# A change to a kernel

A Trainium2 kernel in Tile. Each change is traced through the code before it is run; then its result is given, and at the end why.

## The inputs

From the reference program:

~~~python
kernel_name = 'mk_adaln_ffn_d1_seqx_r4_637a3e'
_drawn_inputs = setup_inputs
def setup_inputs(seed: int=0):
    np.random.seed(seed)
    _w = jnp.asarray
    def _rec_inputs():
        import jax
        import jax.numpy as jnp
        _rk = jax.random.key(seed)
        x = -0.000125 + 0.9999 * jax.random.normal(jax.random.fold_in(_rk, 1), (32, 64, 256), jnp.float32)
        _lenS = 64 - jax.random.randint(jax.random.fold_in(_rk, 7), (32,), 0, max(1, 64 // 4) + 1, jnp.int32)
        _lenS2 = 64 - jax.random.randint(jax.random.fold_in(_rk, 8), (32,), 0, max(1, 64 // 4) + 1, jnp.int32)
        cond_1024 = jax.random.uniform(jax.random.fold_in(_rk, 11), (32, 256), jnp.float32, 0.0, 0.999927)
        return (x, cond_1024)
    x, cond_1024 = _rec_inputs()
    def _L0_cond_setup():
        import jax, jax.numpy as jnp
        import numpy as np
        DT = 0.001
        key = jax.random.key(seed)
        k1, k2 = jax.random.split(key)
        inputs = jax.random.normal(k1, (16, 512, 256), dtype=jnp.float32)
        initial_state = jax.random.uniform(k2, (16, 256), dtype=jnp.float32)
        return {'inputs': inputs, 'initial_state': initial_state}
    _L0_cond_all = _L0_cond_setup()
    _L0_cond_in = {k: v for k, v in _L0_cond_all.items() if k in ()}
    del _L0_cond_all
    def _L0_ffn_setup():
        import jax, jax.numpy as jnp
        import numpy as np
        HID, FFN, E, K = (256, 1024, 8, 2)
        CAP_FACTOR = 1.25
        key = jax.random.key(seed)
        k1, k2, k3, k4 = jax.random.split(key, 4)
        B, T = (4, 512)
        x = jax.random.normal(k1, (B, T, HID), dtype=jnp.float32)
        router_w = jax.random.normal(k2, (E, HID), dtype=jnp.float32) * 0.02
        w1 = jax.random.normal(k3, (E, HID, FFN), dtype=jnp.float32) * 0.02
        w2 = jax.random.normal(k4, (E, FFN, HID), dtype=jnp.float32) * 0.02
        return {'x': x, 'router_w': router_w, 'w1': w1, 'w2': w2}
    _L0_ffn_all = _L0_ffn_setup()
    _L0_ffn_in = {k: v for k, v in _L0_ffn_all.items() if k in ('router_w', 'w1', 'w2')}
    del _L0_ffn_all
    return {'x': x, 'cond_1024': cond_1024, 'L0_ffn_router_w': _L0_ffn_in['router_w'], 'L0_ffn_w1': _L0_ffn_in['w1'], 'L0_ffn_w2': _L0_ffn_in['w2']}
def setup_inputs(seed=0):
    import zlib
    import numpy as np
    out = dict(_drawn_inputs(seed))
    spreads = {}
    factors = {}
    for name, (base, spread) in spreads.items():
        noise = np.random.default_rng([zlib.crc32(name.encode()), seed]).standard_normal(out[name].shape)
        drawn = base * np.exp(spread * noise) if base else spread * noise
        out[name] = jnp.asarray(drawn.astype(out[name].dtype))
    for name, factor in factors.items():
        out[name] = (out[name] * factor).astype(out[name].dtype)
    return out
~~~

## The kernel

This version passes the check below. Parts that the changes do not touch are left out, as marked.

~~~python
from contextlib import ExitStack
import concourse.bass as bass
import concourse.tile as tile
from concourse import mybir
from concourse._compat import with_exitstack
from concourse.ap import dram_disjoint_views
from concourse.masks import make_identity, make_upper_triangular
F32 = mybir.dt.float32
BF16 = mybir.dt.bfloat16
I32 = mybir.dt.int32
U32 = mybir.dt.uint32
AF = mybir.ActivationFunctionType
ALU = mybir.AluOpType
AX = mybir.AxisListType
PSUM = bass.MemoryType.PSUM
DT = 0.001
INV_DT = 999.99995
TINY = 2.0**-126
CAP_FACTOR = 1.25
def tiles_at_most(N, E, K):
    return (K * N + E * 127) // 128
@with_exitstack
# ... lines 23 to 31 left out
):
    nc = tc.nc
    P = 128
    B, T, H = x.shape
    E, _, FF = w1.shape
    N = B * T
    NB = N // P
    HC = H // P
    FC = FF // P
    WE = HC * FF
    assert WE == FC * H
    of = out.rearrange("b t h -> (b t) h")
    const = ctx.enter_context(tc.tile_pool(name="const", bufs=1))
    wpool = ctx.enter_context(tc.tile_pool(name="weights", bufs=1))
    dram = ctx.enter_context(tc.tile_pool(name="dram", bufs=1, space=bass.MemoryType.DRAM))
    cond_sb = const.tile([B, H], F32, name="cond_sb")
    nc.scalar.dma_start(cond_sb, cond)
    x_sb = const.tile([P, NB, H], F32, name="x_sb")
# ... lines 50 to 52 left out
    rw_sb = const.tile([E, H], F32, name="rw_sb")
    nc.scalar.dma_start(rw_sb, router_w)
    w2_sb = wpool.tile([P, E * WE], F32, name="w2_sb")
# ... lines 56 to 65 left out
    spk_dram = dram.tile([N, H], F32, name="spk_dram")
    y_dram = dram.tile([tiles_at_most(N, E, 2) * P, H], F32, name="y_dram")
    shape = (B, T, H, E, FF)
    bad_i = const.tile([P, 1], I32, name="bad_i")
# ... lines 70 to 78 left out
SB = 32
RE = 32
@with_exitstack
def sparse(ctx, tc, xf, x_sb, cond_sb, rw_sb, w1r, w2_sb, out, bad_i, shape):
    nc = tc.nc
    P = 128
    B, T, H, E, FF = shape
    K = 2
    N = B * T
    NB = N // P
    HC = H // P
    FC = FF // P
    WE = HC * FF
    CAP = max(1, int(CAP_FACTOR * N / E * K))
    JT = NB * SB // P
    BT = NB // JT
    W = 2
    JW = JT // W
    BW = NB // W
    D = P // RE
    Q = E // D
    FAR = 4096.0
    assert E * H <= FAR
    FEW = 2.0**100
    UP = 128.0
    TOP = 512.0
    sc = ctx.enter_context(tc.tile_pool(name="sc", bufs=1))
# ... lines 106 to 110 left out
    warm = sc.tile([P, 4], F32, name="warm")
    nc.vector.memset(warm, 0.0)
    nc.scalar.activation(warm, warm, AF.Sqrt)
    zero = sc.tile([P, 1], F32, name="zero")
    nc.vector.memset(zero, 0.0)
    busy = sc.tile([P, 512], BF16, name="busy")
    nc.vector.memset(busy, 0.0)
    selc = sc.tile([3 * B, B], BF16, name="selc")
    selt = sc.tile([3 * B, B, T], BF16, name="selt")
    nc.gpsimd.memset(selc, 0.0)
    def diagonal(ap, base, value):
        nc.gpsimd.affine_select(
            out=ap,
            in_=ap,
            compare_op=ALU.not_equal,
            fill=value,
            base=base,
            pattern=[[-1, ap.shape[1]]],
            channel_multiplier=1,
        )
    def iota(out, pattern, base=0, channel_multiplier=0):
        nc.gpsimd.iota(
            out,
            pattern=pattern,
            base=base,
            channel_multiplier=channel_multiplier,
            allow_small_or_imprecise_dtypes=True,
        )
    for c in range(3):
        diagonal(selc[c * B : (c + 1) * B, :], 0, 1.0)
    trib = sc.tile([P, P], F32, name="trib")
# ... lines 142 to 147 left out
    hid = sc.tile([P, HC], I32, name="hid")
    nc.gpsimd.iota(hid, pattern=[[P, HC]], base=0, channel_multiplier=1)
    hsq = sc.tile([P, HC], I32, name="hsq")
    hlo = sc.tile([P, HC], I32, name="hlo")
    hhi = sc.tile([P, HC], I32, name="hhi")
    nc.gpsimd.tensor_tensor(hsq, hid, hid, ALU.mult)
    C = E + 2
    rwc = sc.tile([P, HC, 3, C + 2], BF16, name="rwc")
    dm = sc.tile([P, P], BF16, name="dm")
# ... lines 157 to 161 left out
    tri = sc.tile([P, P], BF16, name="tri")
    make_upper_triangular(nc, tri)
    tri_up = sc.tile([P, P], BF16, name="tri_up")
    tri_next = sc.tile([P, P], BF16, name="tri_next")
# ... lines 166 to 173 left out
    iota_s = sc.tile([P, SB, BT], BF16, name="iota_s")
    iota(iota_s, [[1, SB], [0, BT]], base=1 + int(UP))
    ident = sc.tile([P, P], F32, name="ident")
    make_identity(nc, ident)
    turn_r = sc.tile([P, SB, BT], F32, name="turn_r")
    iota(turn_r, [[1, SB], [SB, BT]])
    block_r = sc.tile([1, SB, BT], F32, name="block_r")
    iota(block_r, [[0, SB], [1, BT]])
    one = sc.tile([1, 1], F32, name="one")
# ... lines 183 to 186 left out
    bias = sc.tile([P, C], BF16, name="bias")
    nc.gpsimd.memset(bias, 0.0)
    nc.gpsimd.memset(bias[0:1, E : E + 2], FEW)
    ones = sc.tile([P, P], BF16, name="ones")
    nc.gpsimd.memset(ones, 1.0)
    turn = sc.tile([P, 2], F32, name="turn")
    trs = sc.tile([P, P], BF16, name="trs")
    top = sc.tile([P, P], BF16, name="top")
    nc.gpsimd.memset(top, 0.0)
    diagonal(top, 0, TOP)
    iota_r = sc.tile([P, RE, JW], F32, name="iota_r")
    iota(iota_r, [[1, RE], [0, JW]], base=1 + int(TOP))
    info = sc.tile([P, JT, 4], BF16, name="info")
    nc.gpsimd.memset(info[:, :, 2], 1.0)
    w1_row = sc.tile([P, Q, 2], F32, name="w1_row")
    for d in range(D):
        iota(w1_row[d * RE : (d + 1) * RE], [[D * H, Q], [int(FAR), 2]], base=d * H)
    rwt = sc.tile([P, HC, E], F32, name="rwt")
    rtmp = sc.tile([P, HC, E], F32, name="rtmp")
    def pieces(eng, out3, of, tmp):
        eng.tensor_copy(out3[0], of)
        eng.tensor_tensor(tmp, of, out3[0], ALU.subtract)
        eng.tensor_copy(out3[1], tmp)
        eng.tensor_tensor(tmp, tmp, out3[1], ALU.subtract)
        eng.tensor_copy(out3[2], tmp)
    def bc(ap, n):
        return ap.unsqueeze(2).to_broadcast([P, ap.shape[1], n])
    gp = ctx.enter_context(tc.tile_pool(name="gp", bufs=1))
    w1g = gp.tile([P, W, Q, 2, FF], F32, name="w1g")
    def clear(w, q):
        nc.scalar.copy(w1g[:, w, q, 1, :], zero[:, 0:1].to_broadcast([P, FF]))
    big = ctx.enter_context(tc.tile_pool(name="big", bufs=1))
    work = ctx.enter_context(tc.tile_pool(name="work", bufs=6))
    fw = ctx.enter_context(tc.tile_pool(name="fw", bufs=2))
    psum = ctx.enter_context(tc.tile_pool(name="psum", bufs=1, space=PSUM))
    wide = [psum.tile([P, 512], F32, name=f"wide{i}") for i in range(4)]
    mid = [psum.tile([P, 512], F32, name=f"mid{i}") for i in range(2)]
    small = [psum.tile([P, 512], F32, name=f"small{w}") for w in range(W)]
    used = {}
    def few(bank, cols):
        used[id(bank)] = used.get(id(bank), 0) + cols
        return bank[:, 512 - used[id(bank)] : 512 - used[id(bank)] + cols]
    tell = nc.tensor.matmul
    spun = [0]
    def spin(n, cols=512):
        for _ in range(n):
            spun[0] += 1
            nc.tensor.matmul(wide[spun[0] % 2][:, :cols], busy[:, :P], busy[:, :cols], start=True, stop=True)
    con = big.tile([3 * B, H], BF16, name="con")
    ctmp = big.tile([B, H], F32, name="ctmp")
    ge = big.tile([P, NB, H], BF16, name="ge")
    sums = big.tile([P, NB], BF16, name="sums")
    nb = P // T
    def state(i):
        return wide[i % 4][:, :H]
    rels = [None] * NB
    def steps(i, n=1):
        rel = work.tile([P, n, H], F32, name=f"rel{n}")
        nc.scalar.activation(rel, x_sb[:, i : i + n, :], AF.Relu, scale=DT)
        for r in range(n):
            rels[i + r] = rel[:, r, :]
    def summed_up(i):
        nc.tensor.matmul(state(i), trib, rels[i], start=True, stop=False)
    def begun(i):
        nc.tensor.matmul(
            state(i),
            selt[:, i * nb : (i + 1) * nb, :].rearrange("p b t -> p (b t)"),
            con,
            start=False,
            stop=True,
        )
    def floor(i):
        nc.vector.tensor_scalar(
            ge[:, i, :], state(i), 1.0, None, ALU.is_ge, ALU.add, accum_out=sums[:, i : i + 1]
        )
    sel = big.tile([P, JT, SB, BT], BF16, name="sel")
    nxt = big.tile([P, JT, SB, BT], BF16, name="nxt")
    seld = big.tile([P, JT, SB, BT], BF16, name="seld")
    spt = big.tile([P, JT, HC, P], BF16, name="spt")
    best = big.tile([P, JT, 8], F32, name="best")
    oh = big.tile([P, W, E, JW], BF16, name="oh")
    valid = big.tile([P, JT], BF16, name="valid")
    sq = big.tile([P, JT], F32, name="sq")
    root = big.tile([P, JT], F32, name="root")
    gap = big.tile([P, JT], F32, name="gap")
    rk_w, lg_w, tok_w = [None] * W, [None] * W, [None] * W
    NH = 3
    cum = [None] * NH
    hit = [big.tile([P, Q, D, RE, JW], BF16, name=f"hit{n}") for n in range(NH)]
    more = big.tile([P, E, JW], BF16, name="more")
    most = big.tile([P, JW], F32, name="most")
    over = big.tile([P, JW], BF16, name="over")
    far = big.tile([P, W, Q], F32, name="far")
    idx = [
        [[big.tile([P, 1], U32, name=f"idx{w}{q}{k}") for k in range(2)] for q in range(Q)] for w in range(W)
    ]
    def slots_to_rows(n, q, j):
        return hit[n][:, q, :, :, j].rearrange("p d r -> p (d r)")
    def tiles(n):
        return range(JW) if n < 2 else range(JW, JT)
    members = ((0,), (1, 2))
    def strike(n, q):
        nc.vector.tensor_tensor(
            hit[n][:, q],
            cum[n][:, q * D : (q + 1) * D, :].unsqueeze(2).to_broadcast([P, D, RE, JW]),
            iota_r.unsqueeze(1).to_broadcast([P, D, RE, JW]),
            ALU.is_equal,
        )
    def chain(w, between):
        bs, js = slice(w * BW, (w + 1) * BW), slice(w * JW, (w + 1) * JW)
# ... lines 297 to 299 left out
        live = big.tile([P, BW], BF16, name=f"live{w}")
# ... lines 301 to 307 left out
        for j in range(JW):
            t = w * JW + j
            for n, out in enumerate((sel, nxt)):
                nc.vector.tensor_tensor(
                    out[:, t],
                    rk[:, n, j, :].unsqueeze(1).to_broadcast([P, SB, BT]),
                    iota_s,
                    ALU.is_equal,
                )
            nc.vector.tensor_tensor(seld[:, t], sel[:, t], nxt[:, t], ALU.subtract)
            sp = mid[j][:, : HC * P].rearrange("p (c s q) -> p c s q", c=HC, q=BT)
            for c in range(HC):
                for q in range(BT):
                    nc.tensor.matmul(
                        sp[:, c, :, q],
                        ge[:, t * BT + q, c * P : (c + 1) * P],
                        seld[:, t, :, q],
                        start=True,
                        stop=True,
                    )
        for j in range(JW):
            copy = nc.vector.tensor_copy if j == 0 else nc.scalar.copy
            copy(spt[:, w * JW + j].rearrange("p c s -> p (c s)"), mid[j][:, : HC * P])
        between("spikes")
        ps = few(other_bank, JW * C).rearrange("p (j c) -> p j c", c=C)
        pv = few(mid[0], JW * 2).rearrange("p (j c) -> p j c", c=2)
        lg_w[w] = ps
        for j in range(JW):
            tell(ps[:, j], ones, bias, start=True, stop=False)
            for c in range(HC):
                for n in range(3):
                    k = E if n else C
                    tell(
                        ps[:, j, :k],
                        spt[:, w * JW + j, c, :],
                        rwc[:, c, n, :k],
                        start=False,
                        stop=(c, n) == (HC - 1, 2),
                    )
            for c in range(HC):
                for n in range(2):
                    tell(
                        pv[:, j, n:],
                        spt[:, w * JW + j, c, :],
# ... lines 352 to 356 left out
        s1 = pv[:, :, 0]
        nc.scalar.activation(sq[:, js], s1, AF.Square)
        for j in range(JW):
            nc.vector.max(out=best[:, w * JW + j, :], in_=ps[:, j])
        nc.vector.tensor_tensor(
            oh[:, w].rearrange("p e j -> p j e"), ps[:, :, :E], bc(best[:, js, K - 1], E), ALU.is_ge
        )
        for n in members[w]:
            src = more if n == 1 else oh[:, w]
            before = ((more, 0), (more, 1), (oh[:, 1], 0)) if w else ((oh[:, 0], 0),)
            if n == 1:
                before = before[:1]
            cum[n] = few(one_bank, E * JW).rearrange("p (e j) -> p e j", j=JW)
            flat = cum[n].rearrange("p e j -> p (e j)")
            tell(flat, trs, src.rearrange("p e j -> p (e j)"), start=True, stop=False)
            tell(flat, top, src.rearrange("p e j -> p (e j)"), start=False, stop=False)
            for i, (of, j) in enumerate(before):
                last = i == len(before) - 1
                if n == 2 and of is more:
                    tell(
                        cum[n], ones, of[:, :, j : j + 1].to_broadcast([P, E, JW]), start=False, stop=last
                    )
                else:
                    tell(cum[n][:, :, 1], ones, of[:, :, j], start=False, stop=last)
        nc.vector.tensor_tensor(root[:, js], pv[:, :, 1], sq[:, js], ALU.subtract)
        nc.scalar.activation(root[:, js], root[:, js], AF.Relu)
        nc.scalar.activation(root[:, js], root[:, js], AF.Sqrt, scale=0.25)
        between("places")
        nc.vector.tensor_scalar(info[:, js, 3], ps[:, :, E], -2.0 * FEW, None, ALU.is_le)
        strike(members[w][-1], 0)
        nc.vector.scalar_tensor_tensor(info[:, js, 0], s1, 0.5, root[:, js], ALU.mult, ALU.add)
        if w:
            strike(members[w][0], 0)
        nc.vector.tensor_tensor(info[:, js, 1], s1, info[:, js, 0], ALU.subtract)
        ri = few(mid[1], Q * 4).rearrange("p (q c) -> p q c", c=4)
        want = [(n, j) for n in members[w] for j in range(JW)]
        for q in range(Q):
            for s in (slice(0, 1), slice(1, 4)):
                for n, j in want:
                    tell(
                        ri[:, q, s],
                        slots_to_rows(n, q, j),
# ... lines 399 to 412 left out
            for k in range(2):
                nc.gpsimd.indirect_dma_start(
                    out=w1g[:, w, q, k, :],
                    out_offset=None,
                    in_=w1r,
                    in_offset=bass.IndirectOffsetOnAxis(ap=idx[w][q][k], axis=0),
                    bounds_check=E * H - 1,
                    oob_is_err=False,
                )
            between(f"rows{q}")
    place = sc.tile([P, 1], BF16, name="place")
    iota(place, [[1, 1]], channel_multiplier=1)
    blk_j = sc.tile([P, JT], F32, name="blk_j")
    iota(blk_j, [[BT, JT]])
    iota_p = sc.tile([P, P], BF16, name="iota_p")
    iota(iota_p, [[1, P]], base=1)
    iota_o = sc.tile([P, P], F32, name="iota_o")
    iota(iota_o, [[1, P]], base=1)
    own = sc.tile([P, D], F32, name="own")
# ... lines 432 to 434 left out
    what = sc.tile([P, JT, 3], BF16, name="what")
    nc.gpsimd.memset(what[:, :, 2], 1.0)
    xlim = sc.tile([P, 1], F32, name="xlim")
    nc.gpsimd.memset(xlim, -0.9 / (T * DT))
    flag = sc.tile([P, 10], BF16, name="flag")
    nc.gpsimd.memset(flag, 0.0)
    blk = sc.tile([P, JT], F32, name="blk")
    tok1 = sc.tile([P, JT], F32, name="tok1")
    spin(6)
    pieces(nc.vector, [con[c * B : (c + 1) * B, :] for c in range(3)], cond_sb, ctmp)
    for i, n in ((0, 1), (1, 1), (2, 1), (3, 1), (4, 1), (5, 1), (6, 1), (7, 1)):
        steps(i, n)
    for i in range(3):
        summed_up(i)
    for i in range(3):
        begun(i)
        floor(i)
    for i in range(3, BW):
        summed_up(i)
        begun(i)
        floor(i)
# ... lines 456 to 458 left out
        if i == 5:
            nc.vector.tensor_copy(rwc[:, :, 0, C + 1], hhi)
            nc.vector.tensor_copy(rwc[:, :, 1, C + 1], hlo)
    clear(0, 0)
    tp = few(small[1], HC * E).rearrange("p (c e) -> p c e", e=E)
    for c in range(HC):
        nc.tensor.transpose(tp[:, c, :], rw_sb[:, c * P : (c + 1) * P], ident[:E, :E])
# ... lines 466 to 468 left out
    pieces(nc.gpsimd, [rwc[:, :, c, :E] for c in range(3)], rwt, rtmp)
    def second_states(at):
        if at == "live":
            tb = few(small[1], 2)
            tell(tb[:, 0:1], turn_r[0:1].rearrange("p s q -> p (s q)"), one, start=True, stop=True)
            tell(tb[:, 1:2], block_r.rearrange("p s q -> p (s q)"), one, start=True, stop=True)
            nc.scalar.copy(turn, tb)
            clear(0, 1)
            nc.gpsimd.tensor_scalar(trs, turn_r.rearrange("p s q -> p (s q)"), turn[:, 0:1], None, ALU.is_ge)
            nc.gpsimd.tensor_scalar(blk, blk_j, turn[:, 1:2], None, ALU.add)
            nc.gpsimd.tensor_copy(what[:, :, 1], blk)
            nc.gpsimd.tensor_scalar(tok1, blk, float(P), 1.0, ALU.mult, ALU.add)
            for i in (12, 14):
                steps(i, 2)
            summed_up(8)
        if at == "ranks":
            begun(8)
            summed_up(9)
            begun(9)
        if at == "spikes":
            floor(8)
            summed_up(10)
            begun(10)
        if at == "logits":
            summed_up(11)
            begun(11)
        if at == "places":
            summed_up(12)
            begun(12)
        if at == "rows0":
            floor(9)
        if at == "rows1":
            for i in range(10, NB):
                floor(i)
                if i + 3 < NB:
                    summed_up(i + 3)
                    begun(i + 3)
    def others(at):
        if at == "live":
            nc.vector.tensor_reduce(most, cum[0].rearrange("p e j -> p j e"), AX.X, ALU.max)
            nc.vector.tensor_scalar(over, most, TOP + RE, None, ALU.is_gt)
            nc.vector.tensor_tensor(more, oh[:, 0], over.unsqueeze(1).to_broadcast([P, E, JW]), ALU.mult)
        if at in ("ranks", "spikes", "logits", "places"):
            spin(1, 256)
    chain(0, second_states)
    clear(1, 0)
    clear(1, 1)
    chain(1, others)
    nc.scalar.activation(warm, zero[:, 0:1].to_broadcast([P, 4]), AF.Exp)
    spin(8)
    for w in range(W):
        js = slice(w * JW, (w + 1) * JW)
        nc.vector.tensor_tensor(gap[:, js], best[:, js, 1], best[:, js, 0], ALU.subtract)
        nc.vector.tensor_scalar(valid[:, js], lg_w[w][:, :, E], 0.0, None, ALU.is_lt)
        tok_w[w] = few(small[w], JW)
        for j in range(JW):
            tell(
                tok_w[w][:, j : j + 1],
                sel[:, w * JW + j].rearrange("p s q -> p (s q)"),
                place,
                start=True,
                stop=True,
            )
    g0 = big.tile([P, JT], F32, name="g0")
    g1 = big.tile([P, JT], F32, name="g1")
    nc.scalar.activation(g1, gap, AF.Exp)
    nc.scalar.activation(warm, zero[:, 0:1].to_broadcast([P, 4]), AF.Gelu)
    member = [big.tile([P, JW], BF16, name="member0"), big.tile([P, JT], BF16, name="member1")]
    spot = [big.tile([P, JW], BF16, name="spot0"), big.tile([P, JT], BF16, name="spot1")]
    nc.vector.tensor_tensor(member[0], valid[:, :JW], over, ALU.subtract)
    nc.vector.tensor_copy(member[1][:, :JW], over)
    nc.vector.tensor_copy(member[1][:, JW:], valid[:, JW:])
    at = [None] * W
    for w in range(W):
        n = (w + 1) * JW
        at[w] = few(small[w], n)
        tell(at[w], tri, member[w], start=True, stop=False)
        for j in range(n - 1):
            tell(
                at[w][:, j + 1 :],
                ones,
                member[w][:, j : j + 1].to_broadcast([P, n - 1 - j]),
                start=False,
                stop=j == n - 2,
            )
    ohk = big.tile([P, K, JT, E], BF16, name="ohk")
    for w in range(W):
        js = slice(w * JW, (w + 1) * JW)
        nc.vector.tensor_tensor(ohk[:, 0, js], lg_w[w][:, :, :E], bc(best[:, js, 0], E), ALU.is_equal)
    ohj = [oh[:, w].rearrange("p e j -> p j e") for w in range(W)]
    for w in range(W):
        js = slice(w * JW, (w + 1) * JW)
        nc.vector.tensor_tensor(ohk[:, 0, js], ohk[:, 0, js], ohj[w], ALU.mult)
    for w in range(W):
        js = slice(w * JW, (w + 1) * JW)
        nc.vector.tensor_tensor(ohk[:, 1, js], ohj[w], ohk[:, 0, js], ALU.subtract)
    cc = big.tile([P, K, JT], BF16, name="cc")
    for k in range(K):
        nc.vector.tensor_tensor(cc[:, k, :], ohk[:, k, :, k], valid, ALU.subtract)
    cp = few(small[0], K * JT).rearrange("p (k j) -> p k j", k=K)
    tell(cp.rearrange("p k j -> p (k j)"), trs, cc.rearrange("p k j -> p (k j)"), start=True, stop=False)
    for j in range(JT - 1):
        tell(cp[:, :, j + 1 :], ones, bc(cc[:, :, j], JT - 1 - j), start=False, stop=j == JT - 2)
    for w in range(W):
        nc.vector.tensor_tensor(spot[w], at[w], member[w], ALU.mult)
        js = slice(w * JW, (w + 1) * JW)
        nc.vector.tensor_copy(what[:, js, 0], tok_w[w])
    nc.vector.tensor_scalar(g0, g1, 1.0, None, ALU.add)
    nc.vector.tensor_tensor(tok1, tok1, what[:, :, 0], ALU.add)
    nc.vector.reciprocal(g0, g0)
    pos = big.tile([P, K, JT], F32, name="pos")
    nc.vector.tensor_tensor(pos, cp, tok1.unsqueeze(1).to_broadcast([P, K, JT]), ALU.add)
    nc.vector.tensor_tensor(g1, g1, g0, ALU.mult)
    g = big.tile([P, K, JT, E], F32, name="g")
    gsum = big.tile([P, JT, E], F32, name="gsum")
    gpc = big.tile([P, JT, E, 3], BF16, name="gpc")
    def gated():
        for k, gk in enumerate((g0, g1)):
            nc.vector.tensor_tensor(g[:, k], ohk[:, k], bc(gk, E), ALU.mult)
        for k in range(K):
            nc.vector.scalar_tensor_tensor(
                g[:, k, :, k], pos[:, k, :], float(CAP), g[:, k, :, k], ALU.is_le, ALU.mult
            )
        nc.vector.tensor_tensor(gsum, g[:, 0], g[:, 1], ALU.add)
        pieces(nc.vector, [gpc[:, :, :, c] for c in range(3)], gsum, g[:, 0])
    gate = big.tile([P, W, Q], F32, name="gate")
    back = big.tile([P, W, Q, P], F32, name="back")
    gr_w, ro_w = [None] * W, [None] * W
    def returns(w):
        gr = few(small[w], Q * D * 3).rearrange("p (q d c) -> p q d c", d=D, c=3)
        ro = few(small[w], Q)
        gr_w[w], ro_w[w] = gr, ro
        want = [(n, j) for n in members[w] for j in range(JW)]
        for q in range(Q):
            for n, j in want:
                tell(
                    gr[:, q].rearrange("p d c -> p (d c)"),
                    slots_to_rows(n, q, j),
# ... lines 607 to 610 left out
            for n, j in want:
                t = tiles(n)[j]
                tell(
                    ro[:, q : q + 1],
                    slots_to_rows(n, q, j),
                    spot[w][:, t : t + 1],
                    start=(n, j) == want[0],
                    stop=(n, j) == want[-1],
                )
    def returned(w):
        gd = big.tile([P, Q, D], F32, name=f"gd{w}")
        nc.vector.tensor_reduce(gd, gr_w[w], AX.X, ALU.add)
        ros = big.tile([P, Q], F32, name=f"ros{w}")
        nc.vector.tensor_copy(ros, ro_w[w])
        nc.vector.tensor_tensor(gd, gd, own.unsqueeze(1).to_broadcast([P, Q, D]), ALU.mult)
        nc.vector.tensor_reduce(gate[:, w, :], gd, AX.X, ALU.add)
        for q in range(Q):
            nc.vector.tensor_scalar(
                back[:, w, q, :], iota_o, ros[:, q : q + 1], gate[:, w, q : q + 1], ALU.is_equal, ALU.mult
            )
    xg = big.tile([P, W, H], F32, name="xg")
    idx_x = [big.tile([P, 1], U32, name=f"idx_x{w}") for w in range(W)]
    idx_s = [big.tile([P, 1], U32, name=f"idx_s{w}") for w in range(W)]
    def tokens(w):
        n = (w + 1) * JW
        onto = big.tile([P, n, P], BF16, name=f"onto{w}")
        nc.vector.tensor_tensor(onto, bc(spot[w], P), iota_p.unsqueeze(1).to_broadcast([P, n, P]), ALU.is_equal)
        to_ps = few(small[w], 3)
        for j in range(n):
            tell(to_ps, onto[:, j, :], what[:, j, :], start=j == 0, stop=j == n - 1)
        return to_ps
    def tokens_x(w, to_ps):
        to = big.tile([P, 3], F32, name=f"to{w}")
        nc.vector.tensor_copy(to, to_ps)
        tk = big.tile([P, 1], F32, name=f"tk{w}")
        nc.vector.scalar_tensor_tensor(tk, to[:, 1:2], float(P), to[:, 0:1], ALU.mult, ALU.add)
        nc.vector.tensor_copy(idx_x[w], tk)
        none = big.tile([P, 1], F32, name=f"none{w}")
        nc.vector.tensor_scalar(none, to[:, 2:3], -2.0 * N, 2.0 * N, ALU.mult, ALU.add)
        nc.vector.tensor_tensor(idx_s[w], tk, none, ALU.add)
        nc.gpsimd.indirect_dma_start(
            out=xg[:, w, :],
            out_offset=None,
            in_=xf,
            in_offset=bass.IndirectOffsetOnAxis(ap=idx_x[w], axis=0),
            bounds_check=N - 1,
            oob_is_err=False,
        )
    worst = big.tile([P, 10], F32, name="worst")
    xhigh = big.tile([P, W * Q], F32, name="xhigh")
    def check(n, op, value, col, parts=P):
        nc.vector.tensor_scalar(
            flag[:parts, n : n + 1], worst[:parts, col : col + 1], value, None, op
        )
    def checks():
        nc.vector.tensor_reduce(worst[:B, 0:1], cond_sb, AX.X, ALU.max)
        nc.vector.tensor_reduce(worst[:B, 1:2], cond_sb, AX.X, ALU.min)
        check(0, ALU.is_ge, 1.0, 0, B)
        check(1, ALU.is_lt, 0.0, 1, B)
        many = big.tile([P, 8], F32, name="many")
        for w in range(W):
            nc.vector.tensor_reduce(many[:, w : w + 1], lg_w[w][:, :, E], AX.X, ALU.min)
            nc.vector.tensor_reduce(many[:, 4 + w : 5 + w], spot[w], AX.X, ALU.max)
            nc.vector.tensor_reduce(many[:, 6 + w : 7 + w], rk_w[w][:, 0], AX.XY, ALU.max)
        for n in (1, 2):
# ... lines 676 to 680 left out
        nc.vector.tensor_reduce(worst[:, 4:5], many[:, 0:2], AX.X, ALU.min)
        check(4, ALU.is_lt, -4.0 * FEW, 4)
        nc.vector.tensor_reduce(worst[:, 5:6], many[:, 2:4], AX.X, ALU.max)
        check(5, ALU.is_gt, TOP + RE, 5)
        red = big.tile([P, W, JW], F32, name="red")
        for w in range(W):
            nc.vector.tensor_reduce(red[:, w], ohj[w], AX.X, ALU.add)
        flat = red.rearrange("p w j -> p (w j)")
        nc.vector.scalar_tensor_tensor(flat, valid, -float(K), flat, ALU.mult, ALU.add)
        nc.vector.tensor_tensor(flat, flat, flat, ALU.mult)
        nc.vector.tensor_reduce(worst[:, 6:7], flat, AX.X, ALU.max)
        check(6, ALU.is_gt, 0.5, 6)
        nc.vector.tensor_reduce(worst[:, 7:8], gap, AX.X, ALU.min)
        check(7, ALU.is_lt, -60.0, 7)
    order = [(w, q) for q in range(Q) for w in range(W)]
    hs, hts, ys = {}, {}, {}
    def add_rows(u, s):
        w, q = order[u]
        g = w1g[:, w, q]
        nc.vector.tensor_tensor(g[:, 0, s], g[:, 0, s], g[:, 1, s], ALU.add)
    def hidden(u, s):
        w, q = order[u]
        if u not in hs:
            hs[u] = fw.tile([P, FF], F32, name="h")
        nc.scalar.activation(hs[u][:, s], w1g[:, w, q, 0, s], AF.Gelu, scale=INV_DT)
    def turn_rows(u, cs):
        if u not in hts:
            hts[u] = fw.tile([P, FC, P], F32, name="ht")
        for c in cs:
            nc.tensor.transpose(
                wide[c // 4][:, c % 4 * P : (c % 4 + 1) * P], hs[u][:, c * P : (c + 1) * P], ident
            )
    def turned(copy, u, cs):
        lo, hi = cs[0], cs[-1] + 1
        copy(
            hts[u][:, lo:hi, :].rearrange("p c s -> p (c s)"),
            wide[lo // 4][:, lo % 4 * P : (lo % 4 + hi - lo) * P],
        )
    def second(u, cs):
        w, q = order[u]
        ys[u] = wide[2 + u % 2][:, :H]
        for c in cs:
            for d in range(D):
                at = (q * D + d) * WE + c * H
                nc.tensor.matmul(
                    ys[u][d * RE : (d + 1) * RE, :],
                    hts[u][:, c, d * RE : (d + 1) * RE],
                    w2_sb[:, at : at + H],
                    start=(c == 0),
                    stop=(c == FC - 1),
                )
    def taken(u):
        y = fw.tile([P, H], F32, name="y")
        nc.vector.tensor_copy(y, ys[u])
        ys[u] = y
    def look(u):
        n = NB // (W * Q)
        junk = fw.tile([P, n * H], BF16, name="junk")
        nc.scalar.activation(
            junk,
            x_sb[:, u * n : (u + 1) * n, :].rearrange("p i h -> p (i h)"),
            AF.Relu,
            bias=xlim,
            accum_out=xhigh[:, u : u + 1],
        )
    views = [v.rearrange("b t h -> (b t) h") for v in dram_disjoint_views(out, W)]
    def give(u):
# ... lines 748 to 750 left out
        if q == Q - 1:
            o = fw.tile([P, H], F32, name="o")
            nc.vector.tensor_tensor(o, total, xg[:, w, :], ALU.add)
            nc.gpsimd.indirect_dma_start(
                out=views[w],
                out_offset=bass.IndirectOffsetOnAxis(ap=idx_s[w], axis=0),
                in_=o,
                in_offset=None,
                bounds_check=N - 1,
                oob_is_err=False,
            )
    def quarter(n):
        return slice(n * FF // 4, (n + 1) * FF // 4)
    def half(n):
        return slice(n * FF // 2, (n + 1) * FF // 2)
    for n in range(3):
        add_rows(0, quarter(n))
# ... lines 768 to 783 left out
        add_rows(1, half(n))
        hidden(1, half(n))
    taken(0)
    for w in range(W):
        returned(w)
    def turn_all(u):
        turn_rows(u, range(4))
        turn_rows(u, range(4, 8))
        turned(nc.vector.tensor_copy, u, range(4))
        turned(nc.scalar.copy, u, range(4, 8))
    turn_all(1)
    to_ps = [tokens(w) for w in range(W)]
    for w in range(W):
        tokens_x(w, to_ps[w])
    last = W * Q - 1
    for u in range(1, last + 1):
# ... lines 800 to 815 left out
        if u == last:
            bad_ps = few(small[0], 10)
            tell(bad_ps, ones, flag, start=True, stop=True)
        taken(u)
    give(last)
    nbad = big.tile([P, 1], F32, name="nbad")
# ... lines 822 to 824 left out
def general(ctx, tc, x_sb, cond_sb, rw_sb, w1, w2_sb, out, spk_dram, y_dram, shape):
    nc = tc.nc
    P = 128
    B, T, H, E, FF = shape
    K = 2
    N = B * T
    NB = N // P
    HC = H // P
    FC = FF // P
    WE = HC * FF
    CAP = max(1, int(CAP_FACTOR * N / E * K))
    NT = tiles_at_most(N, E, K)
    MAXT = -(-min(K * CAP, N) // P)
    GB = 4
    NG = NB // GB
    BG = GB * P // T
    of = out.rearrange("b t h -> (b t) h").rearrange("(i p) h -> p i h", p=P)
    gc = ctx.enter_context(tc.tile_pool(name="gc", bufs=1))
    w1_sb = gc.tile([P, E * WE], F32, name="w1_sb")
# ... lines 844 to 848 left out
    ident = gc.tile([P, P], F32, name="ident")
    make_identity(nc, ident)
    tri = gc.tile([P, P], F32, name="tri")
    make_upper_triangular(nc, tri)
    trib = gc.tile([P, P], F32, name="trib")
# ... lines 854 to 856 left out
    ones = gc.tile([P, P], F32, name="ones")
    nc.gpsimd.memset(ones, 1.0)
    def iota_f(name, shape, pattern, base=0, channel_multiplier=0):
        t_i = gc.tile(shape, I32, name=name + "_i")
        nc.gpsimd.iota(t_i, pattern=pattern, base=base, channel_multiplier=channel_multiplier)
        t_f = gc.tile(shape, F32, name=name)
        nc.vector.tensor_copy(t_f, t_i)
        return t_f
# ... lines 865 to 869 left out
    slot_u = gc.tile([P, K, NB], U32, name="slot_u")
    gate = gc.tile([P, K, NB], F32, name="gate")
    idx_u = gc.tile([P, NT], U32, name="idx_u")
    off_i = gc.tile([P, NT], I32, name="off_i")
    with ExitStack() as s1:
        big = s1.enter_context(tc.tile_pool(name="big", bufs=1))
        work = s1.enter_context(tc.tile_pool(name="work", bufs=2))
        ps_c = s1.enter_context(tc.tile_pool(name="ps_c", bufs=2, space=PSUM))
        ps_t = s1.enter_context(tc.tile_pool(name="ps_t", bufs=2, space=PSUM))
        ps_1 = s1.enter_context(tc.tile_pool(name="ps_1", bufs=1, space=PSUM))
        initT = big.tile([P, HC, B], F32, name="initT")
        rwT = big.tile([P, HC, E], F32, name="rwT")
        for c in range(HC):
            tp = ps_t.tile([P, 512], F32, tag="tp", name=f"tpi{c}")
            nc.tensor.transpose(tp[:, :B], cond_sb[:B, c * P : (c + 1) * P], ident[:B, :B])
            nc.vector.tensor_copy(initT[:, c, :], tp[:, :B])
            tp = ps_t.tile([P, 512], F32, tag="tp", name=f"tpr{c}")
            nc.tensor.transpose(tp[:, :E], rw_sb[:, c * P : (c + 1) * P], ident[:E, :E])
            nc.vector.tensor_copy(rwT[:, c, :], tp[:, :E])
        lg_ps = ps_1.tile([P, NB, E], F32, name="lg_ps")
        for g in range(NG):
            rates = work.tile([P, GB, H], F32, name="rates")
# ... lines 892 to 894 left out
            spk = work.tile([P, HC, GB * P], F32, name="spk")
            for c in range(HC):
                cs = ps_c.tile([P, BG, T], F32, name="cs")
                csf = cs.rearrange("p b t -> p (b t)")
                for i in range(GB):
                    nc.tensor.matmul(
                        csf[:, i * P : (i + 1) * P],
                        rates[:, i, c * P : (c + 1) * P],
                        trib,
                        start=True,
                        stop=True,
                    )
                ini = initT[:, c, g * BG : (g + 1) * BG].unsqueeze(2)
                acc = work.tile([P, BG, T + 1], F32, name="acc")
                nc.vector.tensor_copy(acc[:, :, 0:1], ini)
                nc.vector.tensor_tensor(acc[:, :, 1:], cs, ini.to_broadcast([P, BG, T]), ALU.add)
                rnd = work.tile([P, BG, T + 1], I32, name="rnd")
                nc.vector.tensor_copy(rnd, acc)
                above = work.tile([P, BG, T + 1], F32, name="above")
                nc.vector.tensor_tensor(above, rnd, acc, ALU.is_gt)
                fl = acc
                nc.vector.tensor_tensor(fl, rnd, above, ALU.subtract)
                nc.vector.tensor_tensor(
                    spk[:, c, :].rearrange("p (b t) -> p b t", t=T),
                    fl[:, :, 1:],
                    fl[:, :, :T],
                    ALU.subtract,
                )
                nc.scalar.mul(spk[:, c, :], spk[:, c, :], INV_DT)
            spt = work.tile([P, GB, H], F32, name="spt")
            for i in range(GB):
# ... lines 926 to 933 left out
                tp = ps_t.tile([P, 512], F32, tag="tp", name=f"tps{g}_{i}")
# ... lines 935 to 941 left out
            )
        def bc(ap, n):
            return ap.unsqueeze(2).to_broadcast([P, ap.shape[1], n])
        pr = big.tile([P, NB, E], F32, name="pr")
        red = big.tile([P, NB], F32, name="red")
        nc.vector.tensor_reduce(red, lg_ps, AX.X, ALU.max)
        nc.vector.tensor_tensor(pr, lg_ps, bc(red, E), ALU.subtract)
        nc.scalar.activation(pr, pr, AF.Exp)
        nc.vector.tensor_reduce(red, pr, AX.X, ALU.add)
        nc.vector.reciprocal(red, red)
        nc.vector.tensor_tensor(pr, pr, bc(red, E), ALU.mult)
        prf = pr.rearrange("p b e -> p (b e)")
        nc.vector.scalar_tensor_tensor(prf, prf, TINY, prf, ALU.is_ge, ALU.mult)
        oh = big.tile([P, K, NB, E], F32, name="oh")
        top = big.tile([P, K, NB], F32, name="top")
        tmp = big.tile([P, NB, E], F32, name="tmp")
# ... lines 958 to 971 left out
        cum_ps = ps_1.tile([P, K * NB * E], F32, name="cum_ps")
        nc.tensor.matmul(cum_ps, tri, ohf, start=True, stop=True)
        tot_ps = ps_1.tile([P, K, NB, E], F32, name="tot_ps")
# ... lines 975 to 977 left out
        tot = big.tile([P, K, NB, E], F32, name="tot")
# ... lines 979 to 981 left out
        while d < NB:
            nxt = big.tile([P, K, NB, E], F32, name=f"sums{d}")
# ... lines 984 to 987 left out
        pos = big.tile([P, K, NB, E], F32, name="pos")
# ... lines 989 to 992 left out
        place = big.tile([P, K * NB], F32, name="place")
        nc.vector.tensor_reduce(place, pos.rearrange("p k b e -> p (k b) e"), AX.X, ALU.add)
        keep = big.tile([P, K * NB], F32, name="keep")
# ... lines 996 to 999 left out
        kept = big.tile([P, K, E], F32, name="kept")
        nc.vector.tensor_scalar(kept, sums[:, :, NB - 1, :], float(CAP), None, ALU.min)
        rows = big.tile([P, E], F32, name="rows")
        nc.vector.tensor_tensor(rows, kept[:, 0, :], kept[:, 1, :], ALU.add)
        over = big.tile([P, E, MAXT], F32, name="over")
# ... lines 1005 to 1007 left out
        ntile = big.tile([P, E], F32, name="ntile")
# ... lines 1009 to 1011 left out
        while d < E:
            nxt = big.tile([P, E], F32, name=f"ends{d}")
# ... lines 1014 to 1016 left out
        base = big.tile([P, K, E], F32, name="base")
# ... lines 1018 to 1020 left out
        past = big.tile([P, NT, E], F32, name="past")
# ... lines 1022 to 1024 left out
        texp = big.tile([P, NT], F32, name="texp")
# ... lines 1026 to 1031 left out
        slot = big.tile([P, K * NB], F32, name="slot")
# ... lines 1033 to 1037 left out
        part_i = big.tile([P, K * NB], I32, name="part_i")
        nc.vector.tensor_scalar(part_i, slot_f.bitcast(I32), P - 1, None, ALU.bitwise_and)
        part = big.tile([P, K * NB], F32, name="part")
        nc.vector.tensor_copy(part, part_i)
        tl = big.tile([P, K * NB], F32, name="tl")
# ... lines 1043 to 1046 left out
        hit = big.tile([P, K * NB, NT], F32, name="hit")
# ... lines 1048 to 1050 left out
        idx_ps = ps_1.tile([P, NT], F32, name="idx_ps")
        for j in range(K * NB):
            i = j % NB
            sel = work.tile([P, P], F32, name="sel")
# ... lines 1055 to 1061 left out
    with ExitStack() as s2:
        xp = s2.enter_context(tc.tile_pool(name="xp", bufs=4))
        hp = s2.enter_context(tc.tile_pool(name="hp", bufs=2))
        yp = s2.enter_context(tc.tile_pool(name="yp", bufs=3))
        ps_x = s2.enter_context(tc.tile_pool(name="ps_x", bufs=1, space=PSUM))
        ps_h = s2.enter_context(tc.tile_pool(name="ps_h", bufs=3, space=PSUM))
        ps_ht = s2.enter_context(tc.tile_pool(name="ps_ht", bufs=2, space=PSUM))
        ps_y = s2.enter_context(tc.tile_pool(name="ps_y", bufs=2, space=PSUM))
        def first(t):
            xg = xp.tile([P, H], F32, name="xg")
# ... lines 1072 to 1084 left out
            xt_ps = ps_x.tile([P, HC, P], F32, name="xt_ps")
            for c in range(HC):
                nc.tensor.transpose(xt_ps[:, c, :], xg[:, c * P : (c + 1) * P], ident)
            xt = xp.tile([P, HC, P], F32, name="xt")
            nc.vector.tensor_copy(xt, xt_ps)
            h = hp.tile([P, FF], F32, name="h")
            for f in range(FF // 512):
                h_ps = ps_h.tile([P, 512], F32, name="h_ps")
# ... lines 1093 to 1102 left out
        def second(t, off, h):
            ht = hp.tile([P, FC, P], F32, name="ht")
            for f in range(FF // 512):
                ht_ps = ps_ht.tile([P, 4, P], F32, name="ht_ps")
# ... lines 1107 to 1110 left out
            y_ps = ps_y.tile([P, H], F32, name="y_ps")
# ... lines 1112 to 1119 left out
            y = yp.tile([P, H], F32, name="y")
# ... lines 1121 to 1129 left out
    with tc.tile_pool(name="op", bufs=4) as op:
        for i in range(NB):
            acc = x_sb[:, i, :]
            for k in range(K):
                yk = op.tile([P, H], F32, tag=f"yk{k}", name=f"yk{k}_{i}")
# ... lines 1135 to 1140 left out
                res = op.tile([P, H], F32, tag=f"res{k}", name=f"res{k}_{i}")
# ... lines 1142 to 1146 left out
_INS = ["x", "cond_1024", "L0_ffn_router_w", "L0_ffn_w1", "L0_ffn_w2"]
_OUTS = [((32, 64, 256), "float32")]
def kernel(**inputs):
# ... lines 1150 to 1156 left out
    for name in _INS:
        a = _np.ascontiguousarray(inputs[name])
        arrays[f"in_{name}_dram"] = a
        args.append(nc.dram_tensor(f"in_{name}_dram", a.shape, _mybir.dt.from_np(a.dtype), kind="ExternalInput").ap())
    for i, (shape, dtype) in enumerate(_OUTS):
        dt = _mybir.dt.from_np(_np.dtype(dtype))
        args.append(nc.dram_tensor(f"out_{i}_dram", shape, dt, kind="ExternalOutput").ap())
# ... lines 1164 to 1169 left out
~~~

## The check

Each version is built for the chip and then run in the instruction-level simulator with its race detector on. The run must end, and the outputs must be finite and agree with the reference within bounds. A version can fail by a data race, a semaphore race, a deadlock, NaN or inf, wrong values, a read of memory that it has not written, or a refusal by the build. The simulator fills memory that was never written with NaN and refuses most reads of bytes that still belong to an earlier tile. Tile gives a tile its slot at its first write; tiles of one tag take their slots in the order in which the code first writes them, while other ready work may be reordered; a deadlock over slots is found when the kernel is built.

## Change 1, to the kernel above

~~~diff
--- before.py
+++ after.py
@@ -469,19 +469,18 @@
     pieces(nc.gpsimd, [rwc[:, :, c, :E] for c in range(3)], rwt, rtmp)
     def second_states(at):
         if at == "live":
+            summed_up(8)
+        if at == "ranks":
             tb = few(small[1], 2)
             tell(tb[:, 0:1], turn_r[0:1].rearrange("p s q -> p (s q)"), one, start=True, stop=True)
             tell(tb[:, 1:2], block_r.rearrange("p s q -> p (s q)"), one, start=True, stop=True)
             nc.scalar.copy(turn, tb)
-            clear(0, 1)
             nc.gpsimd.tensor_scalar(trs, turn_r.rearrange("p s q -> p (s q)"), turn[:, 0:1], None, ALU.is_ge)
             nc.gpsimd.tensor_scalar(blk, blk_j, turn[:, 1:2], None, ALU.add)
             nc.gpsimd.tensor_copy(what[:, :, 1], blk)
             nc.gpsimd.tensor_scalar(tok1, blk, float(P), 1.0, ALU.mult, ALU.add)
             for i in (12, 14):
                 steps(i, 2)
-            summed_up(8)
-        if at == "ranks":
             begun(8)
             summed_up(9)
             begun(9)
@@ -503,6 +502,17 @@
                 if i + 3 < NB:
                     summed_up(i + 3)
                     begun(i + 3)
+    g0 = big.tile([P, JT], F32, name="g0")
+    g1 = big.tile([P, JT], F32, name="g1")
+    ohk = big.tile([P, K, JT, E], BF16, name="ohk")
+    ohj = [oh[:, w].rearrange("p e j -> p j e") for w in range(W)]
+    def choices(w):
+        js = slice(w * JW, (w + 1) * JW)
+        nc.vector.tensor_tensor(gap[:, js], best[:, js, 1], best[:, js, 0], ALU.subtract)
+        nc.vector.tensor_scalar(valid[:, js], lg_w[w][:, :, E], 0.0, None, ALU.is_lt)
+        nc.vector.tensor_tensor(ohk[:, 0, js], lg_w[w][:, :, :E], bc(best[:, js, 0], E), ALU.is_equal)
+        nc.vector.tensor_tensor(ohk[:, 0, js], ohk[:, 0, js], ohj[w], ALU.mult)
+        nc.vector.tensor_tensor(ohk[:, 1, js], ohj[w], ohk[:, 0, js], ALU.subtract)
     def others(at):
         if at == "live":
             nc.vector.tensor_reduce(most, cum[0].rearrange("p e j -> p j e"), AX.X, ALU.max)
@@ -510,16 +520,16 @@
             nc.vector.tensor_tensor(more, oh[:, 0], over.unsqueeze(1).to_broadcast([P, E, JW]), ALU.mult)
         if at in ("ranks", "spikes", "logits", "places"):
             spin(1, 256)
+        if at == "spikes":
+            choices(0)
     chain(0, second_states)
+    clear(0, 1)
     clear(1, 0)
     clear(1, 1)
     chain(1, others)
     nc.scalar.activation(warm, zero[:, 0:1].to_broadcast([P, 4]), AF.Exp)
-    spin(8)
+    spin(2)
     for w in range(W):
-        js = slice(w * JW, (w + 1) * JW)
-        nc.vector.tensor_tensor(gap[:, js], best[:, js, 1], best[:, js, 0], ALU.subtract)
-        nc.vector.tensor_scalar(valid[:, js], lg_w[w][:, :, E], 0.0, None, ALU.is_lt)
         tok_w[w] = few(small[w], JW)
         for j in range(JW):
             tell(
@@ -529,15 +539,22 @@
                 start=True,
                 stop=True,
             )
-    g0 = big.tile([P, JT], F32, name="g0")
-    g1 = big.tile([P, JT], F32, name="g1")
+    spin(2)
+    choices(1)
     nc.scalar.activation(g1, gap, AF.Exp)
     nc.scalar.activation(warm, zero[:, 0:1].to_broadcast([P, 4]), AF.Gelu)
+    cc = big.tile([P, K, JT], BF16, name="cc")
+    for k in range(K):
+        nc.vector.tensor_tensor(cc[:, k, :], ohk[:, k, :, k], valid, ALU.subtract)
     member = [big.tile([P, JW], BF16, name="member0"), big.tile([P, JT], BF16, name="member1")]
     spot = [big.tile([P, JW], BF16, name="spot0"), big.tile([P, JT], BF16, name="spot1")]
     nc.vector.tensor_tensor(member[0], valid[:, :JW], over, ALU.subtract)
     nc.vector.tensor_copy(member[1][:, :JW], over)
     nc.vector.tensor_copy(member[1][:, JW:], valid[:, JW:])
+    cp = few(small[0], K * JT).rearrange("p (k j) -> p k j", k=K)
+    tell(cp.rearrange("p k j -> p (k j)"), trs, cc.rearrange("p k j -> p (k j)"), start=True, stop=False)
+    for j in range(JT - 1):
+        tell(cp[:, :, j + 1 :], ones, bc(cc[:, :, j], JT - 1 - j), start=False, stop=j == JT - 2)
     at = [None] * W
     for w in range(W):
         n = (w + 1) * JW
@@ -551,31 +568,7 @@
                 start=False,
                 stop=j == n - 2,
             )
-    ohk = big.tile([P, K, JT, E], BF16, name="ohk")
-    for w in range(W):
-        js = slice(w * JW, (w + 1) * JW)
-        nc.vector.tensor_tensor(ohk[:, 0, js], lg_w[w][:, :, :E], bc(best[:, js, 0], E), ALU.is_equal)
-    ohj = [oh[:, w].rearrange("p e j -> p j e") for w in range(W)]
-    for w in range(W):
-        js = slice(w * JW, (w + 1) * JW)
-        nc.vector.tensor_tensor(ohk[:, 0, js], ohk[:, 0, js], ohj[w], ALU.mult)
-    for w in range(W):
-        js = slice(w * JW, (w + 1) * JW)
-        nc.vector.tensor_tensor(ohk[:, 1, js], ohj[w], ohk[:, 0, js], ALU.subtract)
-    cc = big.tile([P, K, JT], BF16, name="cc")
-    for k in range(K):
-        nc.vector.tensor_tensor(cc[:, k, :], ohk[:, k, :, k], valid, ALU.subtract)
-    cp = few(small[0], K * JT).rearrange("p (k j) -> p k j", k=K)
-    tell(cp.rearrange("p k j -> p (k j)"), trs, cc.rearrange("p k j -> p (k j)"), start=True, stop=False)
-    for j in range(JT - 1):
-        tell(cp[:, :, j + 1 :], ones, bc(cc[:, :, j], JT - 1 - j), start=False, stop=j == JT - 2)
-    for w in range(W):
-        nc.vector.tensor_tensor(spot[w], at[w], member[w], ALU.mult)
-        js = slice(w * JW, (w + 1) * JW)
-        nc.vector.tensor_copy(what[:, js, 0], tok_w[w])
-    nc.vector.tensor_scalar(g0, g1, 1.0, None, ALU.add)
-    nc.vector.tensor_tensor(tok1, tok1, what[:, :, 0], ALU.add)
-    nc.vector.reciprocal(g0, g0)
+    spin(4)
     pos = big.tile([P, K, JT], F32, name="pos")
     nc.vector.tensor_tensor(pos, cp, tok1.unsqueeze(1).to_broadcast([P, K, JT]), ALU.add)
     nc.vector.tensor_tensor(g1, g1, g0, ALU.mult)
@@ -583,6 +576,15 @@
     gsum = big.tile([P, JT, E], F32, name="gsum")
     gpc = big.tile([P, JT, E, 3], BF16, name="gpc")
     def gated():
+        for w in range(W):
+            nc.vector.tensor_tensor(spot[w], at[w], member[w], ALU.mult)
+            js = slice(w * JW, (w + 1) * JW)
+            nc.vector.tensor_copy(what[:, js, 0], tok_w[w])
+        nc.vector.tensor_scalar(g0, g1, 1.0, None, ALU.add)
+        nc.vector.tensor_tensor(tok1, tok1, what[:, :, 0], ALU.add)
+        nc.vector.reciprocal(g0, g0)
+        nc.vector.tensor_tensor(pos, cp, tok1.unsqueeze(1).to_broadcast([P, K, JT]), ALU.add)
+        nc.vector.tensor_tensor(g1, g1, g0, ALU.mult)
         for k, gk in enumerate((g0, g1)):
             nc.vector.tensor_tensor(g[:, k], ohk[:, k], bc(gk, E), ALU.mult)
         for k in range(K):
@@ -784,14 +786,14 @@
         add_rows(1, half(n))
         hidden(1, half(n))
     taken(0)
-    for w in range(W):
-        returned(w)
+    returned(0)
     def turn_all(u):
         turn_rows(u, range(4))
         turn_rows(u, range(4, 8))
         turned(nc.vector.tensor_copy, u, range(4))
         turned(nc.scalar.copy, u, range(4, 8))
     turn_all(1)
+    returned(1)
     to_ps = [tokens(w) for w in range(W)]
     for w in range(W):
         tokens_x(w, to_ps[w])
~~~

### Trace

**Step 1. Hunks, in order.**
- `second_states`: "live" now holds only `summed_up(8)`. The `tb`, `turn`, `trs`, `blk`, `what[:, :, 1]`, `tok1` and `steps(12/14, 2)` work moves to "ranks". `clear(0, 1)` leaves the function.
- New `choices(w)`: writes `gap`, `valid` and `ohk` for half `w`. `g0`, `g1`, `ohk` and `ohj` are named earlier.
- `others`: `choices(0)` at "spikes".
- After `chain(0, second_states)`: `clear(0, 1)` is issued, touching `w1g[:, 0, 1, 1, :]`.
- `spin(8)` becomes 2 + 2 + 4, on banks `wide[0]` and `wide[1]`. `choices(1)` follows the `tok_w` matmuls.
- `cc` and `cp` move ahead of `at`, so the column order inside `small[0]` changes.
- The block writing `spot`, `what[:, :, 0]`, `g0` and `tok1` is removed from the straight code and placed inside `gated()`, with a `pos` and a `g1` multiply.
- `returned(1)` moves behind `turn_all(1)`.

Sizes: N = 2048, NB = 16, JT = 16·32/128 = 4, BT = 4, W = 2, JW = 2, BW = 8, D = 4, Q = 2. `g0` and `g1` are [128, 4] F32.

**Step 2. Does the moved turn block still precede its readers?** `trs` is read in chain 0 by `tell(flat, trs, ...)`, which stands after `between("spikes")` and before `between("places")`. The "ranks" call lies in a left-out part of `chain`. The name order in `others` and the bodies (`begun(8)` at "ranks", `floor(8)` at "spikes") put it before "spikes". `begun(8)` still follows `summed_up(8)` from "live". `summed_up(12)` at "places" reads `rels[12]`, which `steps(12, 2)` set at "ranks". The readers are served, as far as the printed calls show.

**Step 3. `tb` columns.** `few(small[1], 2)` is now called at "ranks", perhaps behind another `few` on that bank in the left-out lines. `few` hands out columns downward by a running count, so the ranges stay disjoint. Both `tb` matmuls use `start=True`. The PSUM page of the Trainium skill says such a matmul clears the bits of the whole bank, not the data. An accumulation group open across it would suffer, but the printed code issues the pair as a closed unit. Whether a left-out group in `small[1]` is open there is not shown.

**Step 4. `choices(0)` at "spikes" of chain 1.** It reads `best[:, 0:2, 0:2]`, written by chain 0's `nc.vector.max`, then `lg_w[0]`, set in chain 0, and `ohj[0]`, a view of `oh[:, 0]`, written in chain 0. `valid`, `gap` and `ohk` are written under their own names. Each instruction has at most one PSUM tensor input (`lg_w[0]`). `lg_w[0]` keeps its own `few` columns, so chain 1 does not overwrite it. `choices` is defined before `chain(1, others)` and the name `ohj` exists. These reads are covered.

**Step 5. `choices(1)`, `cc`, `cp`, `member`.** `choices(1)` stands after `chain(1, others)`, where `lg_w[1]`, `best[:, 2:4]` and `oh[:, 1]` are written. `exp(g1, gap)` comes after both halves of `gap`. `cc[:, k, :]` reads the complete `ohk` and `valid`. `cp` has 2·4 = 8 columns of `small[0]`, opened by `start=True` and continued for j = 0, 1, 2 with stop at j = 2. Only then does `at[0]` open in `small[0]`, with `start=True` on 2 columns and j = 0 last. The groups follow one another in program order on TensorE, so neither bank clear falls inside the other. Reordering them does no harm.

**Step 6. Where is `clear(0, 1)` now, relative to the gathers?** Chain 0 runs, for q = 0 and 1 and k = 0 and 1, `nc.gpsimd.indirect_dma_start(out=w1g[:, w, q, k, :], ..., oob_is_err=False)`. For w = 0, q = 1, k = 1 the target is `w1g[:, 0, 1, 1, :]`. `clear(w, q)` writes exactly `w1g[:, w, q, 1, :]` with zero. In the old code this happened at "live", before the gather, so that rows out of bounds (skipped by the gather) read as zero. The new line stands after `chain(0, second_states)`. The writes overlap, and Tile orders overlapping writes by program order: gather first, zeros second. The clears for `(0, 0)`, `(1, 0)` and `(1, 1)` still precede their gathers. So for w = 0, q = 1 the second rows are wiped.

**Step 7. Does the wipe matter?** `add_rows` computes `g[:, 0, s] + g[:, 1, s]` for every unit. Order is (0,0), (1,0), (0,1), (1,1), so unit 2 adds zeros instead of the gathered second rows. Any token with two spikes that unit (0, 1) serves (half 0, routed to experts 4 to 7, not moved to `more`) loses one W1 row. `info` carries two indices per token, `info[:, js, 0]` and `info[:, js, 1]`, which are the operands for this. That yields finite, wrong values for such tokens, unless a left-out fallback were taken. It is a fault of kind F, seen only at the final comparison.

**Step 8. The retained lines after `spin(4)`.** The diff leaves these as context:
`nc.vector.tensor_tensor(pos, cp, tok1.unsqueeze(1)..., ALU.add)` and
`nc.vector.tensor_tensor(g1, g1, g0, ALU.mult)`.
Who has written `g0` by then? Its old writers, `nc.vector.tensor_scalar(g0, g1, 1.0, None, ALU.add)` and `nc.vector.reciprocal(g0, g0)`, were removed from the lines above and now stand only inside `gated()`. `gated` is defined further down, so no call can precede this multiply. A search of the lines between `g0 = big.tile(...)` and the multiply finds `choices`, `others`, both `chain` calls, the `clear` and `spin` calls, the `tok_w` matmuls, `exp(g1, gap)` and the `warm` activations, `cc`, `member`, `cp`, `at` and the early `pos`. None writes `g0`, which is a `big` tile of its own with `bufs=1`.

So the multiply reads [128, 4] F32 of `g0` with no writer at all. No reordering helps, since the later write in `gated()` comes after the read in program order and is held behind it.

**Step 9. What would follow from it.** The bytes are either never written (NaN fill) or left over from some earlier owner of the place. With NaN fill, `g1` becomes NaN, then `g0 = g1 + 1` inside `gated()` is NaN too, and so are the gates. The NaN is a consequence; the offending access is the read itself.

The early `pos` is different: `cp` and `tok1` are written ("ranks"), so it is only a stale value, recomputed in `gated()`.

**Step 10. `spot` and `returned`.** `spot[w]` is now written in `gated()`. `returns`, `tokens` and `checks` read it. The calls to `gated()` and `returns` lie in left-out lines, so that order is not settled here. `returned(1)` after `turn_all(1)` touches `small[1]` and `back[:, 1]`, while `turn_all(1)` touches `wide[0]` and `wide[1]`. These are disjoint, and nothing between needs `back[:, 1]`.

**Step 11. Weighing.** Two faults are found. The multiply by `g0` reads unwritten memory on every schedule and comes before the outputs are compared. The late `clear(0, 1)` gives wrong finite values, noticed only at the comparison. The first is met first, so the forecast is a read of memory never written, with NaN as its nearest alternative.

Verdict before the run: it reads memory that it has not written, or goes out of bounds (chance of passing: 2 in 100).

### Result

The version read memory that it had not written, or went out of bounds.

~~~text
RuntimeError: Attempt to read data for sbuf tensor g0_344 (id: 91) accessed memory that's uninitialized
~~~

## Trying a fix

Step 8 found it: `g0_344` is the `g0` tile, uninitialized when the straight-line `g1` multiply reads it. That multiply and the early `pos` are leftovers, repeated in `gated()`, so they go. Step 6's late `clear(0, 1)` must also return ahead of its gather.

~~~diff
--- before.py
+++ after.py
@@ -493,4 +493,5 @@
             begun(11)
         if at == "places":
+            clear(0, 1)
             summed_up(12)
             begun(12)
@@ -524,5 +525,4 @@
             choices(0)
     chain(0, second_states)
-    clear(0, 1)
     clear(1, 0)
     clear(1, 1)
@@ -571,6 +571,4 @@
     spin(4)
     pos = big.tile([P, K, JT], F32, name="pos")
-    nc.vector.tensor_tensor(pos, cp, tok1.unsqueeze(1).to_broadcast([P, K, JT]), ALU.add)
-    nc.vector.tensor_tensor(g1, g1, g0, ALU.mult)
     g = big.tile([P, K, JT, E], F32, name="g")
     gsum = big.tile([P, JT, E], F32, name="gsum")
~~~

`g0` is then first read after `gated()` writes it, and `g1` is multiplied once. `clear(0, 1)` at "places" runs in chain 0 before the printed gathers, so skipped rows read zero and fetched rows survive. No tile or bank column is added. The remaining risk is a left-out call, likely `checks()` or `returns`, that reads `spot` before `gated()` writes it; `returns` likely needs `gpc` from `gated()` anyway, so a pass is expected. Chance of passing: 85 in 100.

The patched version passed the check.

The run confirms the patched version as a whole in the simulator; it was not run on a chip. It cures the `g0` read, since both writers in `gated()` now precede the remaining multiply. Deleting the early `pos` add was not needed, as `cp` and `tok1` were written. No run tested `clear(0, 1)` alone; it still leaves "live", as the change wanted. The forecast's `checks()` and `returns` order was a guess at left-out lines.

## Why change 1 failed

The deciding rule is the check's: a VectorE multiply like this one may not read memory never written. Before the change the `g0` add and `nc.vector.reciprocal(g0, g0)` stood in the straight code ahead of the multiply, and that order protected it. By the code a chip would be harmed too (not run): the leftover scales `g1` by whatever those bytes hold, `g0` is formed from the damaged `g1`, and `gated()` multiplies again.

The trace in hindsight. The forecast was right, and step 8 decided it. Step 2 rested on left-out lines of `chain` for the place of "ranks"; step 3 left open the groups in `small[1]`, and step 10 the calls to `gated()` and `returns`. The failing run settles only `g0`; the pass of the patched version, which keeps those orders, answers these doubts for the simulator. The late `clear(0, 1)` of steps 6 and 7 is gone from the patched version: the call now stands at "places", ahead of the gathers of chain 0. Its wrong values were not run.

To carry over. When a block of statements moves into a function defined further down, check that every straight-line copy left behind still has a writer before it for each operand, and check separately whether an in-place update would now be applied twice.
